# A change to a kernel

A Trainium2 kernel in Tile for eight cores. Each change is traced through the code before it is run; then its result is given, and at the end why.

## The inputs

From the reference program:

~~~python
kernel_name = 'mk_rec_standalone_d1_rec_40f637'
_drawn_inputs = setup_float32
def setup_float32(seed: int = 0):
    np.random.seed(seed)
    _w = jnp.asarray
    def _rec_inputs():
        import jax
        import jax.numpy as jnp
        _rk = jax.random.key(0)
        r_x = 7.22013e-05 + 1.00017 * jax.random.normal(jax.random.fold_in(_rk, 1), (4096, 512), jnp.float32)
        return r_x
    r_x = _rec_inputs()
    def _L0_rec_setup():
        import jax, jax.numpy as jnp
        import numpy as np
        IN, H1, H2, H3, H4, OUT = (512, 2048, 2048, 1024, 512, 1)
        key = jax.random.key(0)
        ks = jax.random.split(key, 12)
        def lin(k, fan_in, fan_out):
            bound = 1.0 / np.sqrt(fan_in)
            k1, k2 = jax.random.split(k)
            W = jax.random.uniform(k1, (fan_out, fan_in), jnp.float32, -bound, bound)
            b = jax.random.uniform(k2, (fan_out,), jnp.float32, -bound, bound)
            return (W, b)
        x = jax.random.normal(ks[0], (16384, IN), jnp.float32)
        cross_w = jnp.ones((IN,), jnp.float32)
        cross_b = jnp.zeros((IN,), jnp.float32)
        W1, b1 = lin(ks[1], IN, H1)
        W2, b2 = lin(ks[2], H1, H2)
        W3, b3 = lin(ks[3], H2, H3)
        W4, b4 = lin(ks[4], H3, H4)
        Wo, bo = lin(ks[5], H4, OUT)
        return {'x': x, 'cross_w': cross_w, 'cross_b': cross_b, 'W1': W1, 'b1': b1, 'W2': W2, 'b2': b2, 'W3': W3, 'b3': b3, 'W4': W4, 'b4': b4, 'Wo': Wo, 'bo': bo}
    _L0_rec_all = _L0_rec_setup()
    _L0_rec_in = {k: v for k, v in _L0_rec_all.items() if k in ('cross_w', 'cross_b', 'W1', 'b1', 'W2', 'b2', 'W3', 'b3', 'W4', 'b4', 'Wo', 'bo', )}
    del _L0_rec_all
    return {
        "r_x": r_x,
        "L0_rec_cross_w": _L0_rec_in["cross_w"],
        "L0_rec_cross_b": _L0_rec_in["cross_b"],
        "L0_rec_W1": _L0_rec_in["W1"],
        "L0_rec_b1": _L0_rec_in["b1"],
        "L0_rec_W2": _L0_rec_in["W2"],
        "L0_rec_b2": _L0_rec_in["b2"],
        "L0_rec_W3": _L0_rec_in["W3"],
        "L0_rec_b3": _L0_rec_in["b3"],
        "L0_rec_W4": _L0_rec_in["W4"],
        "L0_rec_b4": _L0_rec_in["b4"],
        "L0_rec_Wo": _L0_rec_in["Wo"],
        "L0_rec_bo": _L0_rec_in["bo"],
    }
def setup_float32(seed=0):
    import zlib
    import numpy as np
    out = dict(_drawn_inputs(seed))
    spreads = {'L0_rec_cross_w': (1.0, 0.2), 'L0_rec_cross_b': (0.0, 0.8)}
    factors = {'L0_rec_b1': 27.041, 'L0_rec_b2': 8.0, 'L0_rec_b3': 8.0, 'L0_rec_b4': 4.327}
    for name, (base, spread) in spreads.items():
        noise = np.random.default_rng([zlib.crc32(name.encode()), seed]).standard_normal(out[name].shape)
        drawn = base * np.exp(spread * noise) if base else spread * noise
        out[name] = jnp.asarray(drawn.astype(out[name].dtype))
    for name, factor in factors.items():
        out[name] = (out[name] * factor).astype(out[name].dtype)
    return out
def setup_inputs():
    return {k: jnp.asarray(v).astype(jnp.bfloat16) for k, v in setup_float32(0).items()}
~~~

## The kernel

This version passes the check below.

~~~python
from concourse import mybir
BF = mybir.dt.bfloat16
F32 = mybir.dt.float32
ACT = mybir.ActivationFunctionType
ALU = mybir.AluOpType
ET = mybir.EngineType
P = 128
T = 512
H = 256
def input_shard_spec():
    return {"r_x": (("core_a", "core_b", "hbm"), None)}
def kernel(tc, ins, outs):
    nc = tc.nc
    out = outs[0]
    x = ins["r_x"]
    W1, W2, W3, W4 = [ins["L0_rec_W%d" % i] for i in (1, 2, 3, 4)]
    with (
        tc.sbuf_pool(name="const", bufs=1) as cp,
        tc.sbuf_pool(name="raw", bufs=6) as rp,
        tc.sbuf_pool(name="sums", bufs=2) as sp,
        tc.sbuf_pool(name="first", bufs=4) as gp,
        tc.sbuf_pool(name="left", bufs=1) as lp,
        tc.sbuf_pool(name="right", bufs=2) as ip,
        tc.sbuf_pool(name="small", bufs=1) as qp,
        tc.sbuf_pool(name="tmp", bufs=2) as tp,
        tc.sbuf_pool(name="scl", bufs=4) as hp,
        tc.psum_pool(name="ps", bufs=8) as pp,
        tc.manual_schedule(),
    ):
        def bank(dtype=F32, n=T, p=P):
            return pp.tile([p, n], dtype, name="ps", tag="ps")
        def four(t, o, n):
            return t[:, o : o + 4 * n].rearrange("p (k n) -> p k n", k=4)
        xh = ip.tile([P, 8 * T], BF, name="right12", tag="right12")
        xT = [four(xh, s * 4 * H, H) for s in (0, 1)]
        w1 = []
        wlow = rp.tile([P, 8 * T], BF, name="wlow", tag="raw")
        whigh = rp.tile([P, 8 * T], BF, name="whigh", tag="raw")
        def load_w1(r, n):
            t = four(whigh, 4 * (r - 1024), n) if n == T else four(wlow, 4 * r, n)
            nc.sync.dma_start_transpose(out=t, in_=W1[r : r + n, :])
            for m in range(n // P):
                w1.append(t[:, :, m * P : (m + 1) * P])
        nc.sync.dma_start_transpose(out=xT[0][:], in_=x[0:H, :])
        load_w1(0, 256)
        nc.sync.dma_start_transpose(out=xT[1][:], in_=x[H:T, :])
        load_w1(256, 256)
        load_w1(512, 256)
        load_w1(768, 256)
        load_w1(1024, 512)
        load_w1(1536, 512)
        raws = []
        for Wl, pairs in ((W2, 8), (W3, 4)):
            for i in range(pairs):
                t = rp.tile([P, 16, 2 * P], BF, name="raw", tag="raw")
                nc.sync.dma_start_transpose(out=t[:], in_=Wl[i * 256 : (i + 1) * 256, :])
                raws.append(t)
        w4 = rp.tile([P, 8, T], BF, name="w4", tag="raw")
        nc.sync.dma_start_transpose(out=w4[:], in_=W4[:, :])
        crow = cp.tile([8, P], BF, name="crow")
        nc.gpsimd.dma_start(out=crow[0:4, :], in_=ins["L0_rec_cross_w"][:].rearrange("(k p) -> k p", p=P))
        nc.gpsimd.dma_start(out=crow[4:8, :], in_=ins["L0_rec_cross_b"][:].rearrange("(k p) -> k p", p=P))
        ident = cp.tile([64, 64], BF, name="ident")
        nc.gpsimd.memset(ident[:], 1.0)
        nc.gpsimd.affine_select(
            out=ident[:], in_=ident[:], compare_op=ALU.is_equal, fill=0.0, base=0,
            pattern=[[-1, 64]], channel_multiplier=1,
        )
        prow = cp.tile([64, P], BF, name="prow")
        off = {}
        r = 0
        for n in ("b1", "b2", "b3", "b4", "Wo"):
            v = ins["L0_rec_" + n]
            src = v[:, :].flatten() if n == "Wo" else v[:]
            k = src.shape[0] // P
            nc.gpsimd.dma_start(out=prow[r : r + k, :], in_=src.rearrange("(k p) -> k p", p=P))
            off[n] = r
            r += k
        npar = r
        bo = cp.tile([1, 1], BF, name="bo")
        nc.gpsimd.dma_start(out=bo[:], in_=ins["L0_rec_bo"][:].unsqueeze(1))
        z = cp.tile([P, T], BF, name="z")
        nc.vector.memset(z[:], 0.0)
        warm = bank()
        for _ in range(6):
            nc.tensor.matmul(warm[:], lhsT=z[:, 0:P], rhs=z[:], start=True, stop=True)
        zf = cp.tile([P, 1], F32, name="zf")
        nc.scalar.activation(zf[:], z[:, 0:1], ACT.Relu)
        cps = bank(BF, 8)
        nc.tensor.transpose(cps[:], crow[:], ident[0:8, 0:8])
        cwb = cp.tile([P, 8], BF, name="cwb")
        nc.vector.tensor_copy(cwb[:], cps[:])
        cbb = cwb[:, 4:8]
        nc.tensor.matmul(warm[:, 0:H], lhsT=z[:, 0:P], rhs=z[:, 0:H], start=True, stop=True)
        cbf = cp.tile([P, 4], F32, name="cbf")
        nc.vector.tensor_copy(cbf[:], cps[:, 4:8])
        xl = ip.tile([P, 8 * T // 2], F32, name="right12", tag="right12")
        xw1 = xl[:, 0:T].rearrange("p (s t) -> p s t", s=2)
        l1t = xl[:, T : 3 * T]
        h0 = [four(xh, (2 + s) * 4 * H, H) for s in (0, 1)]
        def cross(s):
            xw = bank()
            for k in range(4):
                nc.tensor.matmul(xw[:, 0:H], lhsT=cwb[:, k : k + 1].to_broadcast([P, P]), rhs=xT[s][:, k, :], start=k == 0, stop=k == 3)
            return xw
        def widen(s, xw):
            nc.scalar.activation(xw1[:, s, :], xw[:, 0:H], ACT.Identity, bias=1.0)
        def scale(s, ks):
            for k in ks:
                t = hp.tile([P, H], F32, name="h0t", tag="h0t")
                nc.vector.tensor_tensor(out=t[:], in0=xw1[:, s, :], in1=xT[s][:, k, :], op=ALU.mult)
                if k:
                    nc.scalar.activation(h0[s][:, k, :], t[:], ACT.Identity, bias=cbf[:, k : k + 1])
                else:
                    nc.gpsimd.tensor_scalar(
                        out=h0[s][:, k, :], in0=t[:], scalar1=cbf[:, k : k + 1], scalar2=None, op0=ALU.add
                    )
        par = cp.tile([P, 64], F32, name="par")
        parb = cp.tile([P, 64], BF, name="parb")
        def params():
            pt = bank(BF, 64)
            nc.tensor.transpose(pt[:, :npar], prow[:npar, :], ident[:npar, :npar])
            nc.vector.tensor_copy(par[:, :npar], pt[:, :npar])
            return pt
        c1 = cp.tile([P, 2], F32, name="c1")
        def l1(j, s, rhs):
            ps = bank()
            for m in (0, 1):
                for k in range(4):
                    nc.tensor.matmul(
                        ps[:, m * H : (m + 1) * H], lhsT=w1[2 * j + m][:, k, :], rhs=rhs[s][:, k, :],
                        start=m == k == 0, stop=k == 3, skip_group_check=True,
                    )
            return ps
        def l1_bias():
            ps = bank(n=2)
            for m in (0, 1):
                for k in range(4):
                    nc.tensor.matmul(
                        ps[:, m : m + 1], lhsT=w1[m][:, k, :], rhs=cbb[:, k : k + 1], start=k == 0, stop=k == 3,
                        skip_group_check=True,
                    )
            return ps
        def l1_unscaled(ps, s):
            t = l1t[:, s * T : (s + 1) * T].rearrange("p (m t) -> p m t", m=2)
            nc.vector.tensor_tensor(
                out=t, in0=ps[:].rearrange("p (m t) -> p m t", m=2),
                in1=xw1[:, s : s + 1, :].to_broadcast([P, 2, H]), op=ALU.mult,
            )
            return t
        def half(h, m, c):
            return h[:, m // 2, 2 * c + m % 2, :]
        def l1_evac(src, j, s, bias):
            for m in (0, 1):
                nc.scalar.activation(
                    half(h1, 2 * j + m, s), src[:, m * H : (m + 1) * H], ACT.Relu,
                    bias=bias[:, m : m + 1],
                )
        def l1_b(j):
            b = off["b1"] + 2 * j
            return par[:, b : b + 2]
        FORMS = (
            (0, 0, 1, 1, ALU.add), (1, 0, 0, 0, ALU.subtract), (0, 0, 0, 1, ALU.add), (1, 0, 1, 1, ALU.add),
            (0, 1, 1, 1, ALU.subtract),
        )
        class Right:
            def __init__(self, h, d):
                self.h, self.d = h, d
                self.in12 = None
                self.one = {}
            def t13(self, j):
                nc.vector.tensor_tensor(
                    out=self.d[:, j, 0:2, :], in0=self.h[:, j, 2:4, :], in1=self.h[:, j, 0:3:2, :], op=ALU.subtract
                )
            def t2(self, j):
                nc.vector.tensor_tensor(
                    out=self.d[:, j, 2, :], in0=self.h[:, j, 3, :], in1=self.d[:, j, 0, :], op=ALU.subtract
                )
            def t4(self, j):
                nc.vector.tensor_tensor(
                    out=self.d[:, j, 3, :], in0=self.h[:, j, 1, :], in1=self.d[:, j, 2, :], op=ALU.subtract
                )
            def part(self, j, o, a, b):
                tensor = lambda t: {"h": self.h, "d": self.d}[t[0]][:, j, int(t[1]), :]
                nc.vector.tensor_tensor(out=tensor(o), in0=tensor(a), in1=tensor(b), op=ALU.subtract)
            def tops(self, j):
                return [(512, lambda: self.t13(j)), (256, lambda: self.t2(j)), (256, lambda: self.t4(j))]
            def tsum(self, j):
                for n, fn in self.tops(j):
                    fn()
            def ops12(self, k0, k1, lo, hi, eng):
                if self.in12 is None:
                    self.in12 = ip.tile([P, 8 * T], BF, name="right12", tag="right12")[:].rearrange(
                        "p (x k n t) -> p x k n t", x=2, k=4, n=4
                    )
                if k1 > k0 + 1:
                    o = self.in12[:, lo, k0:k1]
                    h = self.h[:, 2 * k0 : 2 * k1, lo, :].rearrange("p (k r) (c t) -> p k r c t", r=2, c=2)
                else:
                    o = self.in12[:, lo:hi, k0]
                    h = self.h[:, 2 * k0 : 2 * k1, lo:hi, :].rearrange("p r x (c t) -> p x r c t", c=2)
                return self.four(o, h, eng)
            def ops(self, x, k0, k1, eng):
                if x not in self.one:
                    n = "right%d" % x
                    self.one[x] = (ip if x == 5 else lp).tile([P, 4 * T], BF, name=n, tag=n)[:].rearrange("p (k n t) -> p k n t", k=4, n=4)
                d = (self.h if x == 3 else self.d)[:, 2 * k0 : 2 * k1, {5: 0, 4: 3, 3: 3}[x], :].rearrange("p (k r) (c t) -> p k r c t", r=2, c=2)
                return self.four(self.one[x][:, k0:k1], d, eng)
            def inner12(self, *a):
                for n, fn in self.ops12(*a):
                    fn()
            def four(self, o, b, eng):
                n = o.shape[1] * P
                sub = lambda o, x, y: lambda: eng.tensor_tensor(out=o, in0=x, in1=y, op=ALU.subtract)
                return [
                    (2 * n, sub(o[:, :, 0:2, :], b[:, :, :, 1, :], b[:, :, 0, :, :])),
                    (n, sub(o[:, :, 2, :], b[:, :, 1, 1, :], o[:, :, 0, :])),
                    (n, sub(o[:, :, 3, :], b[:, :, 1, 0, :], o[:, :, 2, :])),
                ]
        h1 = cp.tile([P, 8, 4, H], BF, name="h1")
        da, db = [cp.tile([P, 8, 4, H], BF, name=n) for n in ("da", "db")]
        R1 = Right(h1, da)
        class WSums:
            def __init__(self, t):
                self.t, self.n = t, t.shape[1] // 2
                self.s = {}
                self.a = [[t[:, c::2, r * P : (r + 1) * P] for c in (0, 1)] for r in (0, 1)]
            def sum(self, n, eng):
                pool = gp if n == 1 else sp
                self.s[n] = pool.tile([P, 8, P], BF, name="s%d" % n, tag="s%d" % n)
                a, s = self.a, self.get
                i0, i1, op = {
                    1: lambda: (a[1][0], a[1][1], ALU.add), 2: lambda: (s(1), a[0][0], ALU.subtract),
                    3: lambda: (a[0][0], a[1][0], ALU.subtract), 4: lambda: (a[0][1], s(2), ALU.subtract),
                }[n]()
                eng.tensor_tensor(out=s(n), in0=i0, in1=i1, op=op)
            def get(self, n):
                return self.s[n][:, : self.n, :]
        class Left:
            def __init__(self, wa, wb, kind, tag=None, place=None):
                self.w, self.kind = (wa, wb), kind
                self.x = x = 2 if kind == 12 else 1
                tag = tag or "left%d" % kind
                if place is None:
                    place = (ip if tag == "left5" else lp).tile([P, 4 * x * T], BF, name=tag, tag=tag)[:]
                self.s = place.rearrange(
                    "p (n k x m) -> p n k x m", n=4, k=4, x=x
                )
            def a(self, i, r):
                w = self.w[i]
                if self.kind in (3, 5):
                    return w.get({3: 4, 5: 1}[self.kind])[:, r::2, :].unsqueeze(2)
                m, lo = {4: (P, 1), 2: (0, 1)}.get(self.kind, (0, 0))
                t = w.t[:, :, m : m + P].rearrange("p (k r x) m -> p r k x m", r=2, x=2)
                return t[:, r, :, lo : lo + self.x, :]
            def sum(self, n, eng):
                s, a = self.s, self.a
                i0, i1, op = {
                    1: lambda: (a(1, 0), a(1, 1), ALU.add), 2: lambda: (s[:, 0], a(0, 0), ALU.subtract),
                    3: lambda: (a(0, 0), a(1, 0), ALU.subtract), 4: lambda: (a(0, 1), s[:, 1], ALU.subtract),
                }[n]()
                eng.tensor_tensor(out=s[:, n - 1], in0=i0, in1=i1, op=op)
        COL, STEP, HOP = 0.000512, 0.068, 0.1
        def cost(n):
            return STEP + n * 0.00052
        class Flow:
            def __init__(self, ve):
                self.pe, self.ve, self.ae = 0.0, ve, 0.0
                self.jobs, self.outs, self.n, self.free, self.spare, self.direct = [], [], 0, True, 0.2, False
            def job(self, key, n, fn, at=0.0, prio=0):
                self.chain(key, [(n, fn)], at, prio)
            def chain(self, key, ops, at=0.0, prio=0, n=None, after=()):
                if n is None:
                    self.n += 1
                    n = self.n
                self.jobs.append((prio, n, key, cost(ops[0][0]), at, ops, after))
                self.jobs.sort(key=lambda j: j[:2])
            def run(self, j):
                self.jobs.remove(j)
                prio, n, key, c, at, ops, after = j
                self.need(*after)
                ops[0][1]()
                self.ve = max(self.ve, at) + c
                if ops[1:]:
                    self.chain(key, ops[1:], self.ve + 0.13, prio, n)
            def need(self, *keys):
                while True:
                    todo = [j for j in self.jobs if j[2] in keys]
                    if not todo:
                        return
                    self.run(min(todo, key=lambda j: (j[4] > self.ve, j[0], j[1])))
            def fill(self, upto):
                while self.jobs:
                    ready = [j for j in self.jobs if j[4] <= self.ve and not any(i[2] in j[6] for i in self.jobs)]
                    if not ready:
                        at = min(j[4] for j in self.jobs if j[4] > self.ve)
                        if at >= upto:
                            return
                        self.ve = at
                        continue
                    if self.ve + ready[0][3] > upto + 0.05 * len(self.jobs) - 0.15:
                        return
                    self.run(ready[0])
            def vec(self, r, n, out, in0, in1, op=ALU.add):
                if not self.direct:
                    self.fill(r)
                nc.vector.tensor_tensor(out=out, in0=in0, in1=in1, op=op)
                self.ve = max(self.ve, r) + cost(n)
            def copy(self, o, i, r=None):
                r = max(r or 0.0, self.pe) + HOP
                if self.free:
                    self.flush(r)
                nc.scalar.copy(o, i)
                n = i.shape[-1]
                self.ae = max(self.ae, r) + 0.05 + n * 0.00083
                return self.ae + HOP
            def out(self, r, fn, then, late):
                self.outs.append((r, fn, then, late))
                self.outs.sort(key=lambda o: o[0])
            def emit(self, o):
                self.outs.remove(o)
                t, fn, then, late = o
                fn()
                self.ae = max(self.ae, t) + 0.37
                then(self.ae + HOP)
            def flush(self, r):
                while self.outs and max(self.ae, self.outs[0][0]) + 0.37 <= r - self.spare:
                    self.emit(self.outs[0])
            def flush_ready(self):
                while self.outs and self.outs[0][0] <= self.pe:
                    self.emit(self.outs[0])
            def flush_late(self):
                for o in [o for o in self.outs if o[3]]:
                    self.emit(o)
            def flush_all(self, late=True):
                for o in [o for o in self.outs if late or not o[3]]:
                    self.emit(o)
        F = Flow(0.0)
        def f32t(name):
            return tp.tile([P, H], F32, name=name, tag=name)
        def small(name):
            return qp.tile([P, P], F32, name=name, tag=name)
        def matmuls(ps, lhs, rhs, ks, n, start):
            for k in ks:
                nc.tensor.matmul(
                    ps, lhsT=lhs(k), rhs=rhs(k), start=start and k == 0, stop=k == n - 1, skip_group_check=True
                )
                F.pe += rhs(k).shape[-1] * COL
        def inner(x, X, L, R, i):
            al, ar, bl, br = [X[p][:, q * P : (q + 1) * P] for p in "ab" for q in (0, 1)]
            lone = x in (2, 3, 4)
            S = lambda n: lambda k: L.s[:, n - 1, k, i, :]
            A = lambda p, r: lambda k: L.a(p, r)[:, k, i, :]
            src = R.d[:, :, 0, :] if x == 5 else R.d[:, :, 3, :] if x == 4 else R.h[:, :, 3 if x == 3 else x - 1, :]
            B = lambda r, c: lambda k: src[:, 2 * k + r, c * P : (c + 1) * P]
            D = lambda n: lambda k: (R.one[x] if x > 2 else R.in12[:, x - 1])[:, k, {1: 0, 3: 1, 2: 2, 4: 3}[n], :]
            if x == 3:
                pu, t = f32t("c7"), f32t("c7")
                f, u2 = t[:, 0:P], t[:, P:H]
            else:
                f, u2 = [small("%s%d" % (n, x)) for n in ("f", "w")]
                pu = qp.tile([P, H if lone else P], F32, name="u%d" % x, tag="u%d" % x)
            mul = lambda ps, lhs, rhs, start=False: matmuls(ps, lhs, rhs, range(4), 4, start)
            u1 = pu[:, P:H] if lone else pu[:]
            mul(bl, A(0, 0), B(0, 0), lone)
            F.copy(pu[:, 0:P] if lone else al, bl)
            yield
            mul(ar, S(1), D(1))
            F.copy(f[:], ar)
            yield
            mul(bl, S(2), D(2))
            F.copy(u1, bl)
            yield
            mul(al, A(0, 1), B(1, 0))
            yield
            if not lone:
                mul(ar, S(4), B(1, 1))
                F.vec(F.pe + HOP, P, ar, u1, ar)
                yield
            mul(bl, S(3), D(3))
            t = F.copy(u2[:], bl)
            yield
            if lone:
                mul(ar, S(4), B(1, 1))
                yield
            mul(bl, A(1, 1), D(4))
            if lone:
                F.vec(F.pe + HOP, H, X["a"], pu[:], X["a"])
            F.vec(max(t, F.pe + HOP), P, br, u2[:], f[:])
            yield
        class Pair:
            def __init__(self, key, ws, R, hn, i, b0, X):
                self.key, self.ws, self.R, self.hn, self.i, self.X = key, ws, R, hn, i, X
                self.lo, self.hi = 2 * i, 2 * i + 1
                self.bl, self.bh = [par[:, b0 + m : b0 + m + 1] for m in (self.lo, self.hi)]
                self.t = {}
                self.at = {}
                self.start2 = True
                self.place = {}
            def mul(self, m, ps, start, ks=None):
                ws, h, d, t = self.ws, self.R.h, self.R.d, self.ws.t
                s = {3: 4, 5: 1, 6: 2, 7: 3}.get(m)
                F.need((self.key, s))
                lhs = {
                    1: lambda k: t[:, 2 * k, 0:P], 2: lambda k: t[:, 2 * k + 1, 0:P],
                    4: lambda k: t[:, 2 * k + 1, P : 2 * P],
                }.get(m, lambda k: ws.get(s)[:, k, :])
                rhs = {
                    1: lambda k: h[:, k, 0, :], 2: lambda k: h[:, k, 1, :], 3: lambda k: h[:, k, 3, :],
                    4: lambda k: d[:, k, 3, :], 5: lambda k: d[:, k, 0, :], 6: lambda k: d[:, k, 2, :],
                    7: lambda k: d[:, k, 1, :],
                }[m]
                matmuls(ps, lhs, rhs, ks or range(ws.n), ws.n, start)
            def out(self, r, c, src, t):
                def fn():
                    nc.scalar.activation(
                        self.place.get((r, c), half(self.hn, self.hi if r else self.lo, c)), src, ACT.Relu,
                        bias=self.bh if r else self.bl,
                    )
                F.out(t, fn, lambda t: self.done(r, c, t), (r, c) == (1, 0))
            def done(self, r, c, t):
                pass
            def hold(self, n):
                self.t[n] = f32t("c%d" % n)
                self.at[n] = F.copy(self.t[n][:], self.X[1 if n > 5 else n], None)
            def add(self, r, c, n, src, t):
                y = hp.tile([P, H], F32, name="y", tag="h0t")
                F.vec(max(t, self.at[n]), H, y[:], self.t[n][:], src)
                self.out(r, c, y[:], F.ve + HOP + 0.3)
            def add12(self):
                y = hp.tile([P, H], F32, name="y", tag="h0t")
                F.vec(self.at[6], H, y[:], self.t[6][:], self.X[5])
                F.vec(F.pe + HOP, H, y[:], y[:], self.X[3])
                self.out(0, 1, y[:], F.ve + HOP + 0.3)
            def step(self, m, part=None):
                n = self.ws.n
                ks = {None: range(n), 0: range(n // 2), 1: range(n // 2, n)}[part]
                X = self.X[{1: 1, 5: 5, 2: 2, 6: 1, 3: 5, 7: 1, 4: 1}[m]]
                self.mul(m, X, m in (1, 5) or m == 2 and self.start2, ks)
                if part == 0:
                    return
                if m in (6, 7):
                    self.hold(m)
                if m == 3:
                    self.add(0, 1, 6, X, F.pe + HOP)
                if m == 7:
                    self.add(1, 1, 7, self.t[5][:], 0.0)
                if m == 4:
                    self.out(1, 0, X, F.pe + HOP)
        x0w = cross(0)
        widen(0, x0w)
        p00 = l1(0, 0, xT)
        x1w = cross(1)
        p01 = l1(0, 1, xT)
        scale(0, (0, 1))
        widen(1, x1w)
        scale(0, (2, 3))
        scale(1, (0,))
        pt = params()
        scale(1, (1, 2, 3))
        pb1 = l1_bias()
        b = off["b1"]
        nc.vector.tensor_tensor(out=c1[:], in0=pb1[:], in1=par[:, b : b + 2], op=ALU.add)
        nc.vector.tensor_copy(parb[:, :npar], pt[:, :npar])
        J = 3
        h2 = cp.tile([P, 8, 4, H], BF, name="h2")
        scratch = h2[:].rearrange("p j n t -> p (j n) t")
        lsum = scratch[:, 10:15, :].rearrange("p n (k m) -> p n k m", k=2)
        rsum = scratch[:, 0:10, :].rearrange("p (a k) t -> p a k t", k=2)
        la = [[w1[2 * J + r][:, c::2, :] for c in (0, 1)] for r in (0, 1)]
        for n in (3, 2, 0, 4, 1):
            f = FORMS[n]
            nc.gpsimd.tensor_tensor(out=lsum[:, n], in0=la[f[0]][f[1]], in1=la[f[2]][f[3]], op=f[4])
        def l1_rsums():
            for o, s0, k0, s1, k1, op in ((0, 0, 0, 1, 1, ALU.add), (1, 0, 1, 0, 0, ALU.subtract), (2, 1, 0, 1, 1, ALU.subtract)):
                nc.vector.tensor_tensor(out=rsum[:, o], in0=h0[s0][:, k0::2, :], in1=h0[s1][:, k1::2, :], op=op)
            nc.vector.tensor_tensor(
                out=scratch[:, 6:10, :], in0=h0[0][:], in1=h0[1][:], op=ALU.add
            )
        def l1_mul(n, ps, start):
            lhs, rhs = {
                1: (lsum[:, 0], rsum[:, 0]), 2: (lsum[:, 3], h0[0][:, 0::2, :]), 3: (la[0][0], rsum[:, 2]),
                4: (la[1][1], rsum[:, 1]), 5: (lsum[:, 2], h0[1][:, 1::2, :]),
                6: (lsum[:, 1], [rsum[:, 3, 0, :], rsum[:, 4, 0, :]]), 7: (lsum[:, 4], [rsum[:, 3, 1, :], rsum[:, 4, 1, :]]),
            }[n]
            for k in (0, 1):
                nc.tensor.matmul(
                    ps[:, 0:H], lhsT=lhs[:, k, :], rhs=rhs[k] if n > 5 else rhs[:, k, :],
                    start=start and k == 0, stop=k == 1, skip_group_check=True,
                )
        def l1_out(r, c, src):
            m = 2 * J + r
            b = off["b1"] + m
            nc.scalar.activation(half(h1, m, c), src, ACT.Relu, bias=par[:, b : b + 1])
        r0 = l1_unscaled(p00, 0)
        r1 = l1_unscaled(p01, 1)
        l1_evac(l1(1, 0, h0), 1, 0, l1_b(1))
        l1_evac(r0.rearrange("p m t -> p (m t)"), 0, 0, c1)
        l1_evac(l1(2, 0, h0), 2, 0, l1_b(2))
        l1_evac(r1.rearrange("p m t -> p (m t)"), 0, 1, c1)
        l1_rsums()
        e1, e2 = l1(1, 1, h0), l1(2, 1, h0)
        pb, pa, pc = bank(), bank(), bank()
        c, q, v = [hp.tile([P, H], F32, name=n, tag="h0t")[:] for n in ("lc", "lq", "lv")]
        l1_mul(2, pb, True)
        l1_mul(5, pa, True)
        l1_mul(1, pc, True)
        nc.scalar.copy(c, pb[:, 0:H])
        nc.vector.tensor_tensor(out=q, in0=c, in1=pa[:, 0:H], op=ALU.add)
        nc.vector.tensor_tensor(out=v, in0=pc[:, 0:H], in1=q, op=ALU.subtract)
        l1_evac(e1, 1, 1, l1_b(1))
        l1_evac(e2, 2, 1, l1_b(2))
        e = l1(4, 0, h0)
        l1_mul(4, pb, False)
        l1_mul(3, pa, False)
        l1_out(1, 0, pb[:, 0:H])
        l1_out(0, 1, pa[:, 0:H])
        l1_evac(e, 4, 0, l1_b(4))
        R1.tsum(0)
        R1.tsum(1)
        l1_evac(l1(4, 1, h0), 4, 1, l1_b(4))
        l1_mul(7, pb, False)
        l1_mul(6, pa, False)
        for r, ps in ((0, pb), (1, pa)):
            u = hp.tile([P, H], F32, name="lu", tag="h0t")
            nc.vector.tensor_tensor(out=u[:], in0=v, in1=ps[:, 0:H], op=ALU.add)
            l1_out(r, r, u[:])
        R1.tsum(2)
        R1.tsum(4)
        R1.tsum(3)
        W = [WSums(r) for r in raws] + [WSums(w4[:, :, i * 2 * P : (i + 1) * 2 * P]) for i in (0, 1)]
        first, second = Left(W[0], W[1], 1, "left5"), Left(W[0], W[1], 2, "right4")
        R1.inner12(0, 1, 0, 1, nc.gpsimd)
        R1.inner12(1, 2, 0, 1, nc.gpsimd)
        BANKS = {4: "1a 5a 1b 2a 5b 4a", 5: "1a 1b 5a 5b 4a 2a 3a"}
        def banks(g):
            x = {}
            for n in BANKS.get(g, "1a 5a 5b 2a 1b").split():
                b = bank()
                m, p = int(n[0]), n[1]
                x.setdefault(m, {})[p] = b[:, 0:H]
                if m in (2, 3, 4):
                    x[m]["b"] = b[:, H:T]
            return x
        def clear(n, p):
            q = P * (p == "a")
            F.copy(nx[n][p][:, q : q + P], z[:, 0:P])
        for j in range(5, 7):
            for c in (0, 1):
                l1_evac(l1(j, c, h0), j, c, l1_b(j))
            if j == 5:
                R1.tsum(j)
                R1.inner12(2, 3, 0, 1, nc.gpsimd)
            W[j - 5].sum(1, nc.vector)
        e = [l1(7, c, h0) for c in (0, 1)]
        nx = banks(0)
        clear(1, "b")
        clear(1, "a")
        for c in (0, 1):
            l1_evac(e[c], 7, c, l1_b(7))
        R1.inner12(3, 4, 0, 1, nc.vector)
        for fn in (R1.t13, R1.t2, R1.t4):
            fn(6)
            fn(7)
        for s, order in ((first, (1, 2, 4, 3)), (second, (1, 2, 3, 4))):
            for n in order:
                s.sum(n, nc.gpsimd)
        R2, R3 = Right(h2, db), Right(h1[:, 0:4], da)
        def wsum(w, n, prio=0, at=0.0):
            if w < 13:
                F.job((w, n), 1024 if w < 12 else 512, lambda: W[w].sum(n, nc.vector), max(at, F.pe), prio)
            elif w == 13 and n > 1:
                W[w].sum(n, nc.gpsimd)
        wsum(0, 2)
        wsum(0, 4)
        F.ve = 2.0
        F.chain(("i2", 0), R1.ops12(0, 4, 1, 2, nc.vector), 3.75)
        for w, n in ((1, 2), (1, 4), (0, 3), (1, 3), (2, 1), (3, 1)):
            wsum(w, n, 0, 3.9 if w < 2 else 3.0 * w - 1.4)
        F.chain(("i5", 0), R1.ops(5, 0, 4, nc.vector), 3.9, 1)
        PLAIN = "6a0 11a c1b c5b 6a1 3a 11b 6b 7a 3b "
        HEAD = "1 5 2 1 5 2 1 5 2 1 5 2 1 5 2 1 5 2 c1a c5a 1 5 2 "
        ORDER = {
            0: "1 2 5a0 5b0 1 5a1 1 1 1 c5a 5b1 c1a 3a0 c5b 1 6a0 1 6a1 2 c1b 3a1 2 6b0 2 6b1 2 3b0 2 3b1 2 11a 11b 7a 7b 4a r 4b",
            3: HEAD + PLAIN + "f 7b f 4a f 4b0",
            4: "1 5 4B 1 1 5 1 5 1 5 5 2 1 5 2 c1a c5a 1 5 2 6a0 c1b c5b 2 6a1 2 3a0 2 3a1 2 11a 4 6b0 4 11b 6b1 4 3b0 4 "
            "3b1 4 7a0 4 7a1 4 7b 21a 21b",
        }
        ORDER[5] = (
            "1 5 2 1 5 2 1 5 2 3 1 5 2 3 1 5 2 3 1 5 2 3 c1a c5a 4 1 5 2 3 6a0 4 11a c1b c5b 3 6a1 4 11b 3 6b0 4 12a "
            "6b1 4 12b 7a0 4 7a1 4 21a f 7b f 21b"
        )
        USUAL = HEAD + PLAIN + "7b 4a r 4b"
        lfour = rp.tile([P, 8 * T], BF, name="lfour", tag="raw")
        L = pair = None
        for g in range(6):
            R, Rn, base, bn = (R1, R2, 0, "b2") if g < 4 else (R2, R3, 8, "b3")
            ws = 2 * g, 2 * g + 1
            X = nx
            before = pair
            pair = {
                p: Pair(w, W[w], R, Rn.h, w - base, off[bn], {n: X[n][p] for n in X}) for p, w in zip("ab", ws)
            }
            pair["b"].start2 = False
            def rights(Rn=Rn, pair=pair, last=g in (3, 5), deep=g < 4):
                seen, done = {"a": set(), "b": set()}, set()
                k = pair["a"].i // 2
                js = {p: pair[p].i for p in pair}
                pr = -1 if last else 1
                def once(key, has, t, ops, after=()):
                    if key not in done and has:
                        done.add(key)
                        F.chain(key, ops(), t, pr, after=after)
                def all_seen(*blocks):
                    return all(seen[p].issuperset(blocks) for p in "ab")
                def got(p, r, c, t):
                    seen[p].add((r, c))
                    j = js[p]
                    trio, every = seen[p].issuperset([(0, 0), (0, 1), (1, 1)]), len(seen[p]) == 4
                    if deep:
                        once(("t", j), trio, t, lambda: Rn.tops(j)[:2])
                    else:
                        once(("t1", j), seen[p].issuperset([(0, 0), (0, 1)]), t, lambda: [(256, lambda: Rn.part(j, "d0", "h2", "h0"))])
                        once(
                            ("t", j), trio, t,
                            lambda: [(256, lambda: Rn.part(j, "d2", "h3", "d0")), (256, lambda: Rn.part(j, "d1", "h3", "h2"))],
                            (("t1", j),),
                        )
                    once(("t4", j), every, t, lambda: Rn.tops(j)[2:], (("t", j),))
                    if not deep:
                        return
                    ts, t4s = [tuple((n, j) for j in js.values()) for n in ("t", "t4")]
                    if last:
                        for x in (1, 2):
                            once(("i%d" % x, 1, k), all_seen((x - 1, 0)), t, lambda: Rn.ops12(k, k + 1, x - 1, x, nc.vector))
                    else:
                        once(("i12", 1, k), all_seen((0, 0), (1, 0)), t, lambda: Rn.ops12(k, k + 1, 0, 2, nc.vector))
                    once(("i4", 1, k), done.issuperset(t4s), t, lambda: Rn.ops(4, k, k + 1, nc.vector), t4s)
                    once(("i5", 1, k), done.issuperset(ts), t, lambda: Rn.ops(5, k, k + 1, nc.vector), ts)
                for p in pair:
                    pair[p].done = lambda r, c, t, p=p: got(p, r, c, t)
            rights()
            if g == 0:
                chain = {1: inner(1, X[1], first, R, 0), 2: inner(2, X[2], second, R, 0)}
            else:
                chain = {x: inner(x, X[x], L[n], R, i) for x, n, i in ((1, 12, 0), (2, 12, 1), (5, 5, 0), (4, 4, 0), (3, 3, 0)) if x in X}
            if g == 1:
                F.need(("i5", 0))
            if g == 4:
                F.flush_all(False)
                F.need(
                    *[(n, 1, k) for n in ("i1", "i12", "i5") for k in range(4)], *[("t", j) for j in range(8)]
                )
            if g < 5:
                a, b = W[2 * g + 2], W[2 * g + 3]
                N = {n: Left(a, b, n) for n in (12, 5)}
                if g > 2:
                    if g == 4:
                        more = ip.tile([P, 8 * T], BF, name="right12", tag="right12")
                        R2.one[3] = more[:, 0 : 4 * T].rearrange("p (k n t) -> p k n t", k=4, n=4)
                        N[3] = Left(a, b, 3, None, more[:, 4 * T : 8 * T])
                    N[4] = Left(a, b, 4, None, lfour[:, 4 * (g - 3) * T : 4 * (g - 2) * T])
            def lefts(n, ks):
                for k in ks:
                    N[n].sum(k, nc.gpsimd)
            def left_jobs(n, ks, at):
                s = N[n]
                F.chain(("l", n, g + 1), [(512 * s.x, lambda k=k: s.sum(k, nc.vector)) for k in ks], at)
            if 0 < g < 5:
                F.need((2 * g + 2, 1), (2 * g + 3, 1))
                lefts(5, (1, 2, 4, 3))
            if g == 0:
                lefts(12, (1, 2, 4, 3))
                left_jobs(5, (1, 2, 4, 3), 7.5)
            if g == 1:
                F.need((2, 1), (3, 1))
            F.need(("l", 5, g))
            for w in (2 * g + 4, 2 * g + 5):
                wsum(w, 1, 0, F.pe + (4.0, 10.5 if g == 2 else 8.0)[w % 2] if g else (11.2, 15.2)[w % 2])
            if g == 5:
                W[13].sum(1, nc.gpsimd)
            turns = {n: 0 for n in range(8)}
            for o in ORDER.get(g, USUAL).split():
                if o == "r":
                    F.flush_late()
                elif o == "f":
                    F.flush_ready()
                elif len(o) == 1:
                    n = int(o)
                    if g == 0 and n == 2 and turns[n] == 1:
                        F.need(("i2", 0))
                    if g == 4 and n == 2 and not turns[n]:
                        F.flush_all()
                        F.need(
                            *[("i2", 1, k) for k in range(4)]
                        )
                        F.chain(("i3", 1), R2.ops(3, 0, 4, nc.vector), F.pe + 1.0)
                    if n == 3 and not turns[3]:
                        F.need((10, 4), (11, 4), ("i3", 1), ("l", 3, 5))
                    if n == 4 and not turns[4]:
                        F.need(*[("t4", j) for j in range(8)], *[("i4", 1, k) for k in range(4)], ("l", 4, g))
                    next(chain[n])
                    turns[n] += 1
                elif o == "4B":
                    before["b"].step(4, 1)
                    F.chain(("l", 4, 4), [(512, lambda k=k, s=L[4]: s.sum(k, nc.vector)) for k in (1, 2, 4, 3)], F.pe)
                elif o[0] == "c":
                    pair[o[2]].hold(int(o[1]))
                elif o[:2] in ("11", "12", "21"):
                    q = pair[o[2]]
                    if o[1] == "2":
                        q.add12()
                        wsum(q.key + 2, 4)
                    elif o[0] == "1":
                        q.add(0, 0, 1, q.X[2], F.pe + HOP)
                    else:
                        q.add(1, 0, 7, q.X[4], F.pe + HOP)
                else:
                    m, q = int(o[0]), pair[o[1]]
                    F.spare = 0.2 if (g, o) != (2, "7b") else 0.45
                    F.direct = (g, o) == (3, "7b")
                    q.step(m, int(o[2]) if len(o) > 2 else None)
                    F.spare, F.direct = 0.2, False
                    if o == {0: "3b1", 4: "3a1"}.get(g, "6b") and g < 5:
                        nx = banks(g + 1)
                        slots = BANKS.get(g + 1, "1a 5a 5b 2a 1b").split()
                        todo = [(int(s[0]), s[1]) for s in slots if s[0] in "15"]
                        soon = [(int(s[0]), s[1]) for s in slots[: 2 if g == 4 else 3] if s[0] in "15"]
                    if g < 5:
                        when = {"6b": 2, "7a": 2, "3b1": 2} if g < 4 else {"3b0": 1, "7a0": 1, "7a1": 4}
                        for _ in range(when.get(o, 0)):
                            if todo and (todo[0] in soon or o[0] == "7"):
                                clear(*todo.pop(0))
                    s = {6: 2, 3: 4, 7: 3}.get(m)
                    if s and not o[2:] == "0":
                        wsum(q.key + 2, s, 0, F.pe + 5.0 * (g == 3 and o in ("3b", "7a", "7b")))
                    if (g, o) == (4, "3b1"):
                        F.chain(
                            ("l", 3, 5), [(512, lambda k=k, s=N[3]: s.sum(k, nc.vector)) for k in (1, 2, 3, 4)], F.pe, 0, None,
                            ((10, 4), (11, 4)),
                        )
            if 0 < g < 5:
                lefts(12, (1, 2, 4, 3))
            if g == 4:
                lefts(4, (1, 2, 4, 3))
            L = N
        F.flush_all()
        F.fill(1e9)
        h3 = R3.h
        def relu(o, i, m, eng):
            b = par[:, off["b4"] + m : off["b4"] + m + 1]
            if eng == 0:
                nc.scalar.activation(o, i, ACT.Relu, bias=b)
            else:
                nc.vector.tensor_scalar(out=o, in0=i, scalar1=b, scalar2=0.0, op0=ALU.add, op1=ALU.max)
        wo = off["Wo"]
        one = cp.tile([P, P], BF, name="one")
        nc.gpsimd.memset(one[:], 0.0)
        nc.gpsimd.memset(one[:, 0:1], 1.0)
        h21 = qp.tile([P, H], BF, name="f2", tag="f2")
        def column(t, m):
            nc.gpsimd.memset(t[:], 0.0)
            nc.gpsimd.tensor_copy(t[:, 0:1], parb[:, wo + m : wo + m + 1])
            return t
        wo3 = column(cp.tile([P, P], BF, name="wo3"), 3)
        wo1 = column(qp.tile([P, P], BF, name="w2", tag="w2"), 1)
        wo2 = column(qp.tile([P, P], BF, name="w1", tag="w1"), 2)
        wo0 = column(qp.tile([P, P], BF, name="w5", tag="w5"), 0)
        h12 = qp.tile([P, H], BF, name="f5", tag="f5")
        bof = cp.tile([1, 1], F32, name="bof")
        nc.gpsimd.tensor_copy(bof[:], bo[:])
        r4 = lp.tile([P, 4 * T], F32, name="left12", tag="left12")[:].rearrange("p (j n t) -> p j n t", j=2, n=4)
        zt = ip.tile([P, 2 * T], F32, name="right5", tag="right5")
        z4 = qp.tile([P, T], BF, name="u4", tag="u4")
        seen = [0, 0]
        def weigh(m, c):
            n = seen[c]
            seen[c] += 1
            buf = lambda i: zt[:, (2 * c + i) * H : (2 * c + i + 1) * H]
            to = z4[:, c * H : (c + 1) * H] if n else buf(n)
            scalar = par[:, wo + m : wo + m + 1]
            if n:
                nc.vector.scalar_tensor_tensor(
                    out=to, in0=half(r4, m, c), scalar=scalar, in1=buf(n - 1), op0=ALU.mult, op1=ALU.add
                )
            else:
                nc.vector.tensor_scalar(out=to, in0=half(r4, m, c), scalar1=scalar, scalar2=None, op0=ALU.mult)
        Q = H // 2
        h4 = [cp.tile([P, n], BF, name="h4_%d" % i) for i, n in enumerate((H, Q, Q))]
        X = [{1: bank()[:, 0:H]} for i in (0, 1)]
        for x in X:
            x[5] = bank()[:, 0:H]
        for x in X:
            x[2] = bank()[:, 0:H]
        y = [bank() for i in (0, 1)]
        a, b = [Pair(12 + i, W[12 + i], R3, r4, i, off["b4"], X[i]) for i in (0, 1)]
        a.place[1, 0] = h21[:]
        a.place[0, 1], b.place[0, 1] = h12[:], h4[0][:]
        F.free = False
        for m in (1, 5):
            for q in (a, b):
                q.step(m)
                q.hold(m)
        a.step(6)
        b.step(6)
        for q in (a, b):
            q.step(2)
            q.add(0, 0, 1, q.X[2], 0.0)
        F.flush_all()
        weigh(0, 0)
        weigh(2, 0)
        a.step(7)
        b.step(7)
        a.step(3)
        b.step(3)
        F.flush_all()
        weigh(1, 1)
        weigh(3, 1)
        a.step(4)
        F.flush_all()
        def out_row(ps, lhs, rhs, start, stop):
            nc.tensor.matmul(ps, lhsT=lhs[:], rhs=rhs, start=start, stop=stop, skip_group_check=True)
        b.mul(4, b.X[1], False)
        for i in (0, 1):
            relu(h4[1 + i][:], b.X[1][:, i * Q : (i + 1) * Q], 3, i)
        out_row(y[0][:, 0:H], one, z4[:, 0:H], True, False)
        out_row(y[1][:, 0:H], one, z4[:, H:T], True, False)
        out_row(y[0][:, 0:H], wo1, h21[:], False, False)
        out_row(y[1][:, 0:H], wo0, h12[:], False, False)
        out_row(y[1][:, 0:H], wo2, h4[0][:], False, True)
        for i in (0, 1):
            out_row(y[0][:, i * Q : (i + 1) * Q], wo3, h4[1 + i][:], False, i == 1)
        mine = cp.tile([1, T], BF, name="mine")
        nc.scalar.activation(mine[:, H:T], y[1][0:1, 0:H], ACT.Identity, bias=bof[:])
        nc.vector.tensor_scalar(out=mine[:, 0:H], in0=y[0][0:1, 0:H], scalar1=bof[:], scalar2=None, op0=ALU.add)
        every = cp.tile([1, 8, T], BF, name="every")
        with tc.collective(replica_groups=[list(range(8))], shared_outs=[every[:]], sems=1) as cc:
            (recv,) = cc.sems
            inc = cc.remote_dma_broadcast_einops(every[:], mine[:], remote_sem=recv, repeat="R p f -> S p R f")
            cc.wait_inc(recv, inc, acquire=[every[:]])
        nc.sync.dma_start(out=out[:, :].flatten().rearrange("(o t) -> o t", o=1), in_=every[:].rearrange("p r f -> p (r f)"))
~~~

## The check

Each version is built for the chip and then run in the instruction-level simulator with its race detector on. The run must end, and the outputs must be finite and agree with the reference within bounds. A version can fail by a data race, a semaphore race, a deadlock, NaN or inf, wrong values, a read of memory that it has not written, or a refusal by the build. The simulator fills memory that was never written with NaN and refuses most reads of bytes that still belong to an earlier tile. Tile gives a tile its slot at its first write; tiles of one tag take their slots in the order in which the code first writes them, while other ready work may be reordered; a deadlock over slots is found when the kernel is built.

## Change 1, to the kernel above

~~~diff
--- before.py
+++ after.py
@@ -766,6 +766,7 @@
         wo1 = column(qp.tile([P, P], BF, name="w2", tag="w2"), 1)
         wo2 = column(qp.tile([P, P], BF, name="w1", tag="w1"), 2)
         wo0 = column(qp.tile([P, P], BF, name="w5", tag="w5"), 0)
+        h22 = qp.tile([P, H], BF, name="f1", tag="f1")
         h12 = qp.tile([P, H], BF, name="f5", tag="f5")
         bof = cp.tile([1, 1], F32, name="bof")
         nc.gpsimd.tensor_copy(bof[:], bo[:])
@@ -794,45 +795,51 @@
             x[2] = bank()[:, 0:H]
         y = [bank() for i in (0, 1)]
         a, b = [Pair(12 + i, W[12 + i], R3, r4, i, off["b4"], X[i]) for i in (0, 1)]
-        a.place[1, 0] = h21[:]
+        b.place[1, 1] = h22[:]
         a.place[0, 1], b.place[0, 1] = h12[:], h4[0][:]
         F.free = False
-        for m in (1, 5):
-            for q in (a, b):
-                q.step(m)
-                q.hold(m)
-        a.step(6)
-        b.step(6)
+        for q in (a, b):
+            q.step(1)
+            q.hold(1)
+        for q in (a, b):
+            q.step(5)
+            q.hold(5)
         for q in (a, b):
             q.step(2)
             q.add(0, 0, 1, q.X[2], 0.0)
+        a.step(6)
+        b.step(6)
         F.flush_all()
         weigh(0, 0)
         weigh(2, 0)
-        a.step(7)
-        b.step(7)
+        for q in (a, b):
+            q.mul(7, q.X[1], False)
+            t = hp.tile([P, H], F32, name="y", tag="h0t")
+            F.vec(0.0, H, t[:], q.t[5][:], q.X[1])
+            q.out(1, 1, t[:], F.ve)
         a.step(3)
         b.step(3)
         F.flush_all()
         weigh(1, 1)
-        weigh(3, 1)
-        a.step(4)
-        F.flush_all()
+        a.mul(4, a.X[1], False)
+        relu(h21[:], a.X[1], 1, 1)
         def out_row(ps, lhs, rhs, start, stop):
             nc.tensor.matmul(ps, lhsT=lhs[:], rhs=rhs, start=start, stop=stop, skip_group_check=True)
         b.mul(4, b.X[1], False)
         for i in (0, 1):
             relu(h4[1 + i][:], b.X[1][:, i * Q : (i + 1) * Q], 3, i)
         out_row(y[0][:, 0:H], one, z4[:, 0:H], True, False)
-        out_row(y[1][:, 0:H], one, z4[:, H:T], True, False)
-        out_row(y[0][:, 0:H], wo1, h21[:], False, False)
+        out_row(y[1][:, 0:H], wo3, h22[:], True, False)
+        out_row(y[1][:, 0:H], one, z4[:, H:T], False, False)
         out_row(y[1][:, 0:H], wo0, h12[:], False, False)
         out_row(y[1][:, 0:H], wo2, h4[0][:], False, True)
+        out_row(y[0][:, 0:H], wo1, h21[:], False, False)
         for i in (0, 1):
             out_row(y[0][:, i * Q : (i + 1) * Q], wo3, h4[1 + i][:], False, i == 1)
         mine = cp.tile([1, T], BF, name="mine")
         nc.scalar.activation(mine[:, H:T], y[1][0:1, 0:H], ACT.Identity, bias=bof[:])
-        nc.vector.tensor_scalar(out=mine[:, 0:H], in0=y[0][0:1, 0:H], scalar1=bof[:], scalar2=None, op0=ALU.add)
+        nc.scalar.activation(mine[:, 0:Q], y[0][0:1, 0:Q], ACT.Identity, bias=bof[:])
+        nc.vector.tensor_scalar(out=mine[:, Q:H], in0=y[0][0:1, Q:H], scalar1=bof[:], scalar2=None, op0=ALU.add)
         every = cp.tile([1, 8, T], BF, name="every")
         with tc.collective(replica_groups=[list(range(8))], shared_outs=[every[:]], sems=1) as cc:
             (recv,) = cc.sems
~~~

### Trace

1. The diff, hunk by hunk.
 - First hunk: `h22 = qp.tile([P, H], BF, name="f1", tag="f1")`, pool `qp` with `bufs=1`, 512 B per partition.
 - Second hunk, placement: `a.place[1, 0]` is dropped and `b.place[1, 1] = h22[:]` is added.
 - Second hunk, order: step 1 and hold 1 for a and b, then step 5 and hold 5, then step 2 and `add`, then step 6. It touches banks X[1], X[5], X[2] and tags c1, c5, c6, h0t.
 - Step 7 is replaced by `q.mul(7, ...)`, a vector add of `q.t[5]` and `q.X[1]`, and `q.out(1, 1, t[:], F.ve)`. Tag c7 is no longer used here.
 - `weigh(3, 1)` is removed. `a.step(4)` with its flush becomes `a.mul(4, ...)` and `relu(h21[:], a.X[1], 1, 1)`.
 - The `out_row` calls: `wo3`/`h22` opens y[1], `z4[:, H:T]` follows without start, and `wo1`/`h21` moves later.
 - The last evacuation of y[0] is split: columns 0:Q on ScalarE, Q:H on VectorE.

2. `h22` and tag f1. In `inner`, x == 1 takes `small("f1")`, [P, 128] F32, 512 B; `h22` is 256 bf16, also 512 B. Does an old f1 tile still have readers? The last one is in group 5's chain 1, whose read `F.vec(max(t, F.pe + HOP), P, br, u2[:], f[:])` is emitted before this tail. `h22` is first written by the activation of `b.out(1, 1)`, which comes later on ScalarE and does not feed that read. No slot cycle follows, and the place is clean.

3. The step 1, 5, 2, 6 order. Step 1 starts X[1] and `hold(1)` copies it to t[1]. Step 5 starts X[5] and `hold(5)` copies it to t[5]. Step 2 starts X[2], because `start2` is True for both of these pairs, and `add(0, 0, 1, ...)` forms t[1] + X[2]. Step 6 accumulates in X[1], and `if m in (6, 7): self.hold(m)` sets t[6] and `at[6]`. Does step 2 lose anything that step 6 supplied? It reads `at[1]` only. Each X entry is its own `bank()`: three per pair plus two for `y` makes eight, the pool's count. So a `start` in one bank clears no other group's bits, which the Trainium skill's PSUM page ties to the bank and the quadrants written.

4. h0t slots, `bufs=4`. The order is y for a(0,0) and b(0,0), then t for a(1,1) and b(1,1), then y for a(0,1) and b(0,1). The fifth write takes the first slot, whose reader is the (0,0) activation. That activation is emitted by `F.flush_all()` before the `mul(7)` loop. On ScalarE it stands behind the hold copies of step 6, which wait only on TensorE. No cycle. Tags c1, c5 and c6 have two tiles each for `bufs=2`.

5. The inlined step 7. `self.mul(7, ...)` accumulates m7 onto X[1] = m1 + m6. The old code computed t[7] + t[5], with t[7] a copy of X[1]; the new one adds t[5] and X[1] directly. One operand is in SBUF and one in PSUM, which keeps to the one-PSUM-input limit of VectorE. The `mul(4)` that follows writes X[1] after that read in program order, and Tile tracks the dependency. `F.vec(0.0, ...)` calls `fill`, whose job list was emptied by `F.fill(1e9)`. The arithmetic is unchanged.

6. Outputs of (1,1). `self.place.get((r, c), half(self.hn, ...))` sends a to `half(r4, 1, 1)` and b to `h22`. Both are emitted by the `F.flush_all()` after step 3. So a's channel 1 of token half 1 is read by `weigh(1, 1)`, and b's channel 3 of token half 1 sits in `h22`, to be weighted by `wo3` on TensorE. That split is consistent with removing `weigh(3, 1)`.

7. What does the remaining `weigh` write for half 1? The function is not in the diff. Its lines are `n = seen[c]`, `seen[c] += 1`, and `to = z4[:, c * H : (c + 1) * H] if n else buf(n)`.
 - Half 0, first call: `weigh(0, 0)`, seen[0] = 0, so n = 0, `to = buf(0)`, that is zt[:, 0:256].
 - Half 0, second call: `weigh(2, 0)`, n = 1, `to = z4[:, 0:256]`, with `in1=buf(0)`.
 - Half 1, only call: `weigh(1, 1)`, seen[1] = 0, so n = 0, `to = buf(0)` with c = 1, that is zt[:, 512:768].
 Before the change `weigh(3, 1)` was the second call for half 1, with n = 1, and it alone wrote z4[:, 256:512].

8. Does anything else write z4[:, H:T]? The name appears in `z4 = qp.tile([P, T], BF, name="u4", tag="u4")`, in `weigh`, and in the `out_row` calls. No memset covers it. The diff keeps the reader: `out_row(y[1][:, 0:H], one, z4[:, H:T], False, False)`. So TensorE reads 512 B per partition that this tile never wrote.

9. What lies in those bytes? Tag u4 with `bufs=1` earlier held chain 4's `pu`, `[P, H]` F32 because x = 4 is `lone`: 1024 B, the same size as z4. z4 takes the slot at its first write, in `weigh(2, 0)`, which covers only the first 512 B. The second 512 B still belong to the old u4 tile. The check refuses such a read. Even without a refusal, the weighted channel 1 of half 1 would be missing from the sum, since it stays in zt.

10. Is the read certain? It is a plain unconditional matmul, and no schedule supplies a writer. It comes ahead of the collective and the output.

11. Remaining places. `relu(h21[:], a.X[1], 1, 1)` uses the b4 bias of channel 1 on VectorE, reads PSUM and writes SBUF: legal, and the right channel for a's (1,0). `h21` is written before its moved `out_row`. y[1] opens with `wo3`/`h22` (start True) over all 256 columns, so the later accumulations have their start. y[0] opens with `one`/z4[:, 0:H], which `weigh(2, 0)` wrote. The split evacuation puts ScalarE and VectorE in one bank of y[0]; Tile serializes same-bank accesses of two engines. `mine` is covered by 0:Q, Q:H and H:T.

12. Weighing. Slots, banks, accumulation starts and the Winograd sums all hold. One fault is certain on every schedule: removing `weigh(3, 1)` leaves z4[:, H:T] without a writer while the `one` matmul still reads it. That read meets bytes of the earlier u4 tile, before any wrong value could reach the output. The forecast is a failure by reading memory that this tile has not written.

Verdict before the run: it reads memory that it has not written, or goes out of bounds (chance of passing: 3 in 100).

### Result

The version read memory that it had not written, or went out of bounds.

~~~text
concourse.bass_interp.WorkerFailure: Worker process crashed during simulation: 1 (exit code 1), 2 (exit code 1), 3 (exit code 1), 4 (exit code 1), 5 (exit code 1), 6 (exit code 1), 7 (exit code 1), 8 (exit code 1)
Worker 1 raised RuntimeError: Attempt to read data for sbuf tensor u4_2158 (id: 284) accessed memory that's potentially conflicting with
- u4_1970 (line 362, id: 252)
(The other workers' errors are in this exception's `raised`, and on stderr.)
~~~

## Trying a fix

Steps 7 to 9 found this fault: u4_2158 is z4, and u4_1970 is the earlier tile of tag u4 (line 362). The repair must make `weigh(1, 1)`, now half 1's only weighing, write z4[:, H:T] itself, with `weigh(3, 1)` still gone.

~~~diff
--- before.py
+++ after.py
@@ -779,5 +779,5 @@
             seen[c] += 1
             buf = lambda i: zt[:, (2 * c + i) * H : (2 * c + i + 1) * H]
-            to = z4[:, c * H : (c + 1) * H] if n else buf(n)
+            to = z4[:, c * H : (c + 1) * H] if n or c else buf(n)
             scalar = par[:, wo + m : wo + m + 1]
             if n:
~~~

`weigh(1, 1)` takes the `tensor_scalar` branch and fills all 256 columns of z4[:, H:T], so the `one` matmul reads only written bytes. Half 0 keeps its float32 partial in zt. Channel 3 of half 1 arrives once, through h22 and wo3. No tile or slot is added. The remaining risk is a fault in the reordered tail that the first one hid, such as the f1 slot or the h0t tiles; recounting them shows none. Chance of passing: 91 in 100.

The patched version passed the check.

The pass confirms that the one-line patch lets every read of z4 meet written bytes and keeps the outputs within bounds; the patched version was not run on a chip. It cures the fault: `weigh(1, 1)` now supplies its product to the matmul. `weigh(3, 1)` stays removed and no part of the change is given up.

## Why change 1 failed

The rule that decides the case is the check's own: most reads of bytes that still belong to an earlier tile are refused, this matmul's among them. Before the change each half had two calls of `weigh`, and the second of each pair, with n = 1, filled that half's slice of `z4`; this protected the `one` matmul of half 1.

On a chip (not run) the matmul would take stale bytes of the fp32 tile as bf16, and half 1 would lose the channel that `wo + 1` weighs, so its outputs would be wrong.

The trace in hindsight. The forecast was right. Step 7 decided it by running `seen` for both halves; steps 8 and 9 found no other writer and named the older u4 tile, which the message confirms.

Step 2 holds: the last `vec` of group 5's chain 1 is the last reader of f1, and it is emitted before the tail. Step 4's "which wait only on TensorE" is too narrow: the copies of `hold(6)` also take c6 slots that `add12` of group 5 read on VectorE. Those reads are emitted earlier, so its conclusion of no cycle stands.

The patched version's pass leaves steps 3 to 6 and 11 without a fault that the check sees.

To carry over. When a change removes one call of a helper that picks its output buffer by a call counter, recount the calls per index and check that every slice still read downstream is still written before the read, by a remaining call or by another instruction.
